# A change to a kernel

A Trainium2 kernel in raw Bass. Each change is traced through the code before it is run; then its result is given, and at the end why.

## The inputs

The reference program's inputs, by name, type and shape:

~~~text
x: float32 [4, 256, 256]
ctx_1024: float32 [4, 256, 128]
fside_BxSx2_0: float32 [4, 256, 2]
g_xattn: float32 [2]
g_ffn: float32 [2]
L0_xattn_in_proj_w: float32 [256, 128]
L0_xattn_conv_w: float32 [256, 1, 4]
L0_xattn_conv_b: float32 [256]
L0_xattn_x_proj_w: float32 [40, 256]
L0_xattn_dt_proj_w: float32 [256, 8]
L0_xattn_dt_proj_b: float32 [256]
L0_xattn_A_log: float32 [256, 16]
L0_xattn_D: float32 [256]
L0_ffn_gate_w: float32 [8, 256]
L0_ffn_gate_proj: float32 [8, 176, 256]
L0_ffn_up_proj: float32 [8, 176, 256]
L0_ffn_down_proj: float32 [8, 256, 176]
L1_xattn_Wq: float32 [256, 256]
L1_xattn_Wkv: float32 [128, 512]
L1_xattn_Wout: float32 [256, 256]
L1_xattn_bout: float32 [256]
L1_ffn_W_gate: float32 [16, 256]
L1_ffn_W_qkv: float32 [768, 256]
~~~

## The kernel

This version passes the check below. Parts that the changes do not touch are left out, as marked.

~~~python
from contextlib import ExitStack
import concourse.bass as bass
from concourse import mybir
F32 = mybir.dt.float32
BF16 = mybir.dt.bfloat16
I32 = mybir.dt.int32
ALU = mybir.AluOpType
ACT = mybir.ActivationFunctionType
AX = mybir.AxisListType
P = 128
B, L, C = 4, 256, 256
T = B * L // P
NT = B * L
# ... lines 14 to 16 left out
E, FD = 8, 176
NF = E * FD // P
H1, D1 = 32, 8
H2, D2 = 16, 16
# ... lines 21 to 27 left out
RING = 4
BCR = 3
UNITS = 2 * B
PAIRS = NS // 2
SCANS = B * PAIRS
# ... lines 33 to 35 left out
ROWS1 = 9 * D1
# ... lines 37 to 39 left out
def flamingo_program(nc, d, out):
    ctx = ExitStack()
    with ctx:
        def sb(name, shape, dt=F32):
            return ctx.enter_context(nc.sbuf_tensor(name, shape, dt))
        sems = {}
        def S(name):
            if name not in sems:
                sems[name] = ctx.enter_context(nc.semaphore(name))
            return sems[name]
# ... lines 50 to 59 left out
        tg = sb("tg", [P, 4])
# ... lines 61 to 67 left out
        ident = sb("ident", [P, P])
# ... lines 69 to 77 left out
        wqkv = heads_w[:, 0:6 * C].rearrange("p (k c) -> p k c", k=2)
        wout = heads_w[:, 6 * C:8 * C].rearrange("p (k c) -> p k c", k=2)
# ... lines 80 to 84 left out
        vaug = vflat[:, 0:T * H1 * V1].rearrange("p (t h e) -> p t h e", t=T, h=H1)
# ... lines 86 to 93 left out
        def at(o, shape, dt=F32, rows=P, row0=0):
            n = 1
            for s in shape:
                n *= s
            w = n if dt != BF16 else n // 2
            assert 0 <= o and o + w <= AREA
            a = area[row0:row0 + rows, o:o + w]
            if dt != F32:
                a = a.bitcast(dt)
            if len(shape) == 2:
                a = a.rearrange("p (a b) -> p a b", a=shape[0])
            elif len(shape) == 3:
                a = a.rearrange("p (a b c) -> p a b c", a=shape[0], b=shape[1])
            return a
        BCAT = 4 * 2048
        DBU = BCAT + BCR * 1024
        WEIGHTS = DBU + 2048
        DOWN = WEIGHTS + 2 * 2816
# ... lines 112 to 127 left out
        ctxT = at(o, [NT]); o += NT
# ... lines 129 to 144 left out
        gate_up_w = at(WEIGHTS, [4 * NF, P])
        downT = at(DOWN, [NF, C])
        hid = at(HID, [NF, 512])
        sg = at(0, [2, L]); ab = at(2 * L, [L])
        PAIR = 2 * 16 * 256 // 2
        slot_at = [BCAT, PAIR, WEIGHTS, 0]
# ... lines 151 to 162 stand in the diff
                return at(3 * L + L * f, [L])
            if q:
# ... lines 165 to 173 left out
        mrow = sb("mrow", [48, 2, 256], BF16)
        rec = sb("rec", [P, T, 16])
# ... lines 176 to 178 left out
        qr, osb, attn = k1T, k2T, xn
# ... lines 180 to 188 left out
        fin = sinT[:, 0:2 * C].rearrange("p (a b) -> p a b", a=2)
        psum = ctx.enter_context(nc.psum_tensor("psum", [P, 8, 512], F32))
        def bank(i, n=1):
            return psum[:, i:i + n, :].rearrange("p a b -> p (a b)")
        def state(i):
            return bank(2 * (i % 2), 2)
# ... lines 195 to 197 left out
        def batch_of(u):
            return 2 * (u // 4) + u % 2
# ... lines 200 to 218 stand in the diff
                return 4 * prob_of[s - 1] + 3 if s - 1 in prob_of else None
            return 4 * prob_of[s] + i // 2 - 1 if i % 2 == 0 and s in prob_of else None
        def half_at(s):
# ... lines 222 to 227 stand in the diff
            return 6 + (NF * q + NF - 1) % 2
        def tw_group(f):
            return f // 4
        tw_groups = [[f for f in range(NF) if f // 4 == n] for n in range(3)]
# ... lines 232 to 237 left out
        def _(sp):
            def load(dst, name, s):
                sp.dma_start(dst, d[name]).then_inc(S(s), 16)
# ... lines 241 to 251 left out
            for n, name in enumerate(("gateT", "upT")):
                for k in range(2):
                    sp.dma_start(gate_up_w.rearrange("p (f n k) c -> p f n k c", n=2, k=2)[:, :, n, k, :],
                                 d[name][:, k, :].rearrange("p (f c) -> p f c", f=NF)).then_inc(S("ld_moe"), 16)
# ... lines 256 to 259 left out
            def load_b(i):
# ... lines 261 to 263 left out
                if i >= BCR:
                    sp.wait_ge(S("dBu_ready"), i - BCR + 1)
                sp.dma_start(Bs[i % BCR], bcd[q][0, n:n + 2, :].unsqueeze(0).to_broadcast([P, 2, L]))\
                  .then_inc(S(f"b_slot{i % BCR}"), 16)
            def load_c(i):
                q, n = i // PAIRS, 2 * (i % PAIRS)
                if i >= BCR:
                    sp.wait_ge(S("prod_ready"), i - BCR + 1)
                sp.dma_start(Cs[i % BCR], bcd[q][1, n:n + 2, :].unsqueeze(0).to_broadcast([P, 2, L]))\
                  .then_inc(S(f"c_slot{i % BCR}"), 16)
# ... lines 274 to 280 stand in the diff
                for f in tw_groups[n]:
                    for e, p0, p1 in experts_of(f):
                        sp.dma_start(tw_tile(q, f)[p0:p1, :], twd[q][e].unsqueeze(0).to_broadcast([p1 - p0, L]))\
# ... lines 284 to 290 left out
            store_bc(0)
            for i in range(BCR):
# ... lines 293 to 306 stand in the diff
                q, n = (i - 15) // PAIRS, (i - 15) % PAIRS
                if i >= 15 and n < 3:
# ... lines 309 to 311 left out
                if i == SCANS - 1:
                    store_k(0)
                if i == 20:
                    sp.wait_ge(S("hid_ready"), NF)
                    sp.dma_start(bout[:, :], d["bout"].to_broadcast([P, C])).then_inc(S("ld_bout"), 16)
                    load(wq1[:, :, :], "wq1", "ld_late")
# ... lines 318 to 324 left out
            def load_k(u):
                k, b = 16 * half_of(u), batch_of(u)
                sp.dma_start(ks[u % RING][0:ROWS1, :, :],
                             kd.rearrange("h c a e t -> (c a e) h t")[:, k:k + 16, L * b:L * b + L])\
                  .then_inc(S(f"k_slot{u % RING}"), 16)
            def load_q(u):
                k, b = 16 * half_of(u), batch_of(u)
                for c in range(3):
                    sp.dma_start(qs[u % RING][24 * c:24 * c + 24, :, :],
                                 qd.rearrange("h a e t -> (a e) h t")[:, k:k + 16, L * b:L * b + L])\
                      .then_inc(S(f"q_slot{u % RING}"), 16)
            def first_k(u):
                sp.dma_start(ks[u][ROWS1:ROWS1 + 3, :, :], d["ones3"]).then_inc(S(f"k_slot{u}"), 16)
                load_k(u)
            def store_q(half, k):
                for c in range(3):
# ... lines 341 to 375 stand in the diff
                    sp.wait_ge(S("logit"), 16 * (u - LAG + 1))
                    load_k(u + LAG)
# ... lines 378 to 386 stand in the diff
                for k in range(2):
                    for c, name in enumerate(("q2_high", "q2_mid", "q2_low")):
# ... lines 389 to 392 left out
            def load_q2(b):
                rows_of = q2d.rearrange("h a e t -> (a e) h t")[:, :, L * b:L * b + L]
                for r, n in ((0, 48), (48, 48), (96, 32)):
                    sp.dma_start(qs2[b][r:r + n, :, :], rows_of[0:n]).then_inc(S(f"q_slot{b}"), 16)
# ... lines 397 to 405 stand in the diff
                    sp.wait_ge(S("lt"), 8 * (b + RING + 1))
                    load_q2(b)
                for b in (2 * half, 2 * half + 1):
                    load_m2(b)
            for t in range(T // 2):
                sp.wait_ge(S("fin_ready"), t + 1)
# ... lines 412 to 414 left out
        def _(pe):
# ... lines 416 to 421 left out
            def x_dbl(half):
                pe.wait_ge(S("u_ready"), 2 * half + 2)
                for k in range(2):
                    m = pe.matmul(psum[0:40, 4 + half, :].rearrange("p (b l) -> p b l", b=2), xproj[:, k, 64:104],
                                  uh[half][:, :, L * k:L * k + L], start=(k == 0), stop=(k == 1))
                m.then_inc(S("xdbl"), 1)
            def dt_pre(half):
                pe.wait_ge(S("xd_copied"), half + 1)
                for k in range(2):
                    pe.matmul(bank(6 + k), dtw[:, P * k:P * k + P], xd[32:40, half, :],
                              start=True, stop=True).then_inc(S("dtpre"), 1)
# ... lines 433 to 438 stand in the diff
                if j >= 2:
                    pe.wait_ge(S("aux_read"), j - 1)
                if j < 8:
                    k, c = j // 2 % 2, j % 2
                    m = pe.matmul(o, (wk1, wk2)[j // 4][:, P * k:P * k + P], ctxT[:, HT * c:HT * c + HT],
                                  start=True, stop=True)
# ... lines 445 to 460 stand in the diff
                for n in range(2):
                    m = pe.matmul(bank(y_bank(i // PAIRS)), ident[:, :], prod[i % 2][:, 512 * n:512 * n + 512],
                                  start=False, stop=(n == 1 and i % PAIRS == PAIRS - 1), skip_group_check=True)
                m.then_inc(S("y_sum"), 1)
            def add_input(q):
                for k in range(2):
                    pe.matmul(bank(y_bank(q))[:, L * k:L * k + L], diagD[:, k, :], u[q][:, k, :],
                              start=(k == 0), stop=False, skip_group_check=True)
            def turn_y(q):
                pe.wait_ge(S("y_gated"), q + 1)
                for t in range(2):
                    for k in range(2):
                        m = pe.transpose(psum[:, y_bank(q), C * t + P * k:C * t + P * k + P],
                                         yT[:, k, P * (2 * q + t):P * (2 * q + t) + P], ident[:, :])
                m.then_inc(S("y_turned"), 1)
            def turn_first(q):
                pe.wait_ge(S("x1"), q + 1)
                for k in range(2):
                    for t in range(2 * q, 2 * q + 2):
                        if k == 0:
                            pe.wait_ge(S("xn1"), t + 1)
                        m = pe.transpose(psum[:, y_bank(q), L * k + P * (t % 2):L * k + P * (t % 2) + P],
                                         xn[:, t, P * k:P * k + P], ident[:, :])
# ... lines 484 to 514 stand in the diff
                        pe.wait_ge(S(ready), t + 1)
                    m = pe.transpose(psum[:, at, P * (t % 4):P * (t % 4) + P], xn[:, t, P * k:P * k + P], ident[:, :])
                m.then_inc(S(turned), 1)
            def router(q):
                pe.wait_ge(S("n1_out"), q + 1)
                for t in range(2 * q, 2 * q + 2):
                    for k in range(2):
                        m = pe.matmul(psum[:, y_bank(q), E * (t % 2):E * (t % 2) + E], xnT[:, k, P * t:P * t + P],
                                      wg8[:, k, :], start=(k == 0), stop=(k == 1))
                m.then_inc(S("router"), 1)
            def turn_weights(q):
                pe.wait_ge(S("tw_ready"), q + 1)
                for t in range(2 * q, 2 * q + 2):
                    m = pe.transpose(psum[0:E, y_bank(q), L + P * (t % 2):L + P * (t % 2) + P], rl[:, t, :], ident[:, :])
# ... lines 529 to 534 stand in the diff
                    pe.wait_ge(S("x2"), q)
                for n in range(2):
                    for k in range(2):
                        m = pe.matmul(psum[:, 6 + g % 2, L * n:L * n + L], gate_up_w[:, 4 * f + 2 * n + k, :],
                                      xnT[:, k, L * q:L * q + L], start=(k == 0), stop=(k == 1))
                m.then_inc(S("gate_up"), 1)
# ... lines 541 to 546 stand in the diff
                    if f == 5 and q < 3:
                        (turn_y, turn_first)[t](q + 1)
# ... lines 549 to 551 left out
                    if t == 0:
                        pe.wait_ge(S("hid_ready"), NF * q + f + 1)
                    m = pe.matmul(psum[:, down_bank(q), C * t:C * t + C],
                                  hid[:, f, L * (q % 2) + P * t:L * (q % 2) + P * t + P], downT[:, f, :],
                                  start=(f == 0), stop=(f == NF - 1))
                if t:
                    m.then_inc(S("down"), 1)
            def maxima(n):
# ... lines 560 to 564 left out
                (maxima1(u, i, jj) if u < UNITS else maxima2(u - UNITS, i, jj)).then_inc(S("logit"), 1)
            def ready1(u):
                pe.wait_ge(S(f"k_slot{u % RING}"), 16 + 16 * (u // RING + 1))
                pe.wait_ge(S(f"q_slot{u % RING}"), 48 * (u // RING + 1))
            def maxima1(u, i, jj):
                qt, g = i // 4, i % 4
# ... lines 571 to 591 left out
            pe.wait_ge(S("ld_down"), 16)
# ... lines 593 to 622 left out
            pe.wait_ge(S("prod_ready"), SCANS)
            router(3)
            for f in range(NF):
                if f == TURN_W:
                    turn_weights(3)
                gate_up(3, f)
                if f < 2:
                    q_half(0, f, 1, 2 + f)
                if f >= MAX0:
                    for n in range(2 * (f - MAX0), 2 * (f - MAX0) + 2):
# ... lines 633 to 639 stand in the diff
                if G:
                    pe.wait_ge(S("o_copied"), G)
                for kt in range(2):
                    q0 = P * kt if u >= UNITS else 0
                    for j in range(4):
                        v = values1(G, kt, j) if u < UNITS else va2[:, 2 * (u - UNITS) + kt, :]
                        m = pe.matmul(psum[32 * j:32 * j + 32, 6, q0:256], v,
# ... lines 647 to 650 left out
            def turn_values(s, u, qt):
                pe.wait_ge(S("o_copied"), 4 * u + 4)
                pe.wait_ge(S("m_copied"), {9: 8, 10: 8 + qt, 12: 10, 13: 11, 14: 12, 15: 12}.get(s, s))
                if u or qt:
                    pe.wait_ge(S("o_norm"), 2 * u + qt)
                for g in range(4):
# ... lines 657 to 662 stand in the diff
                elif s == LAG + 1:
                    pe.wait_ge(S("q_out"), 8)
                else:
                    pe.wait_ge(S("o_norm"), {10: 15, 11: 16, 12: 18, 13: 20}.get(s, 2 * (s - LAG - 1)))
                if s == 7:
                    pe.wait_ge(S("a_out0"), 2)
                if s == 8:
                    pe.wait_ge(S("x3"), 2)
                if s == 11:
                    pe.wait_ge(S("a_out1"), 2)
                turn_m(u, 7)
# ... lines 674 to 695 left out
            def turn_keys(half, at):
                pe.wait_ge(S("kt_ready"), half + 1)
                for t in range(4):
                    pe.transpose(psum[:, at, P * t:P * t + P], kt[half][:, t, 0:P], ident[:, :])
                    m = pe.transpose(psum[0:19, at + 1, P * t:P * t + P], kt[half][:, t, P:P + 19], ident[:, :])
                m.then_inc(S("ks_turned"), 1)
            def side(s, i):
                half, p = side_place(s, i)
                if (s, i) in ((6, 6), (10, 5)):
                    pe.wait_ge(S("o_norm"), 8 * (half_at(s) + 1))
                    turn_half(half_at(s), 0, 7, None, "a_turned")
                if (s, i) in ((6, 7), (10, 6)):
# ... lines 708 to 713 stand in the diff
                if (s, i) == (7, 7):
                    pe.wait_ge(S("x3"), 1)
# ... lines 716 to 721 left out
                if p == 2:
                    pe.wait_ge(S("max"), 16 * (UNITS + 2 * half))
# ... lines 724 to 745 left out
                if 0 <= job < 6:
                    if job == 0:
                        pe.wait_ge(S("m_copied"), 2)
# ... lines 749 to 758 left out
            def probs1(u, g, kt, at):
                for j in range(4):
                    m = pe.matmul(psum[:, at + j // 2, 256 * (j % 2):256 * (j % 2) + 256],
                                  ks[u % RING][0:ROWS1 + 3, 4 * g + j, P * kt:P * kt + P],
                                  qs[u % RING][0:ROWS1 + 3, 4 * g + j, :], start=True, stop=True)
                return m
            def values1(G, kt, j):
# ... lines 766 to 772 stand in the diff
                n = P * (qt + 1)
                o = psum[:, jj, 0:2 * n]
                for j in range(2):
                    h = 4 * g + 2 * jj + j
                    pe.matmul(o[:, n * j:n * j + n], qs2[b][:, h, P * qt:P * qt + P],
# ... lines 778 to 794 left out
            for s in STEPS:
                now = prob_of.get(s)
                for i in range(8):
# ... lines 798 to 801 left out
                    if (s, i) in turn_at:
                        turn_maxima(s, turn_at[s, i])
                    if now is not None:
                        n = 8 * now + i
                        if i == 0:
                            pe.wait_ge(S(f"m_slot{now % RING}"), m_loaded(now))
                        if n >= 2:
                            pe.wait_ge(S("prob"), n - 1)
                        if now < UNITS:
                            m = probs1(now, i // 2, i % 2, 2 + 2 * (i % 2))
# ... lines 812 to 823 stand in the diff
            q, p2, count = qr[:, k, hs], tmpq_of[half][:, k, :], 3 * half
            def done(ins, c):
# ... lines 826 to 848 left out
        def _(act):
            chain = [0]
            def link(ins):
                chain[0] += 1
                ins.then_inc(S("act_chain"), 1)
                act.wait_ge(S("act_chain"), chain[0])
# ... lines 855 to 859 left out
            def turned_out(half, k, at):
                act.wait_ge(S("n2_turned"), 2 * half + k + 1)
                act.activation(xnT[:, k, 512 * half:512 * half + 512], bank(at), ACT.Copy).then_inc(S("n2_out"), 1)
            def q_out(half, n, k, at):
# ... lines 864 to 867 left out
                act.activation(dst, bank(at), ACT.Copy).then_inc(S("q_out"), 1)
            def m_out(u, at):
                act.wait_ge(S("m_turned"), u + 1)
                if u >= 2:
                    act.wait_ge(S(f"m_slot{(u - 2) % RING}"), m_loaded(u - 2))
                act.activation(mrow[:, u % 2, :], psum[0:48, at, 0:256], ACT.Copy).then_inc(S("m_copied"), 1)
            def load(dst, name, s):
                act.dma_start(dst, d[name]).then_inc(S(s), 16)
# ... lines 876 to 898 left out
            def xd_out(half):
                act.wait_ge(S("xdbl"), half + 1)
                act.activation(xd[:, half, :], psum[0:40, 4 + half, :], ACT.Copy).then_inc(S("xd_copied"), 1)
            def softplus_in(half, k, s):
                act.wait_ge(S("dtpre"), 2 * half + k + 1)
                pre = bank(6 + k).rearrange("p (b l) -> p b l", b=2)
                act.activation(s, pre, ACT.Abs, bias=dtb[:, k:k + 1]).then_inc(S("dtpre_read"), 1)
                act.activation(dth[half][:, :, L * k:L * k + L], pre, ACT.Relu, bias=dtb[:, k:k + 1])\
                   .then_inc(S("dtpre_read"), 1)
# ... lines 908 to 916 left out
            act.wait_ge(S("dtpre_read"), 4)
# ... lines 918 to 920 left out
            act.wait_ge(S("vaug_ones"), 1)
# ... lines 922 to 939 left out
            def decay(i):
                q, p = i // PAIRS, i % PAIRS
                if i % (2 * PAIRS) == 0:
                    act.wait_ge(S("w_ready"), q // 2 + 1)
                if i >= 2:
                    act.wait_ge(S("prod_ready"), i - 1)
                act.activation(state(i).rearrange("p (a l) -> p a l", l=L)[:, :, 0], consts[:, 0:4], ACT.Copy, scale=0.0)
                for n in range(2):
                    for k in range(2):
                        m = act.activation(bank(2 * (i % 2) + n)[:, L * k + 1:L * k + L], dt[q][:, k, 1:L], ACT.Exp,
                                           scale=negA[:, k, 2 * p + n:2 * p + n + 1])
                m.then_inc(S("dA_ready"), 1)
            def aux_out(j):
                o = bank(6 + j % 2)
                act.wait_ge(S("aux_done"), j + 1)
                cs = slice(512 * (j % 2), 512 * (j % 2) + 512)
                if j < 8:
                    m = act.activation((k1T, k2T)[j // 4][:, j // 2 % 2, cs], o, ACT.Copy)
                elif j < 10:
# ... lines 959 to 977 stand in the diff
                act.activation(ssp, ssp if n else esp, ACT.Copy, scale=scale, bias=add).then_inc(S("series_add"), 1)
            for i in range(PAIRS - 1):
                decay(i + 2)
# ... lines 981 to 985 left out
                if i == 2:
                    act.wait_ge(S("dtpre_read"), 8)
# ... lines 988 to 1013 left out
            def n1_out(q):
                act.wait_ge(S("n1_turned"), q + 1)
                act.activation(xnT[:, :, L * q:L * q + L], bank(y_bank(q)).rearrange("p (k t) -> p k t", k=2),
                               ACT.Copy).then_inc(S("n1_out"), 1)
            def second_weight(q):
                act.wait_ge(S("m_diff"), q + 1)
                hs = slice(2 * q, 2 * q + 2)
                act.activation(th[:, hs], wb[:, hs], ACT.Tanh, scale=0.5).then_inc(S("th_ready"), 1)
            def weights_out(q):
# ... lines 1023 to 1028 stand in the diff
                k, c = n % 2, n // 2
                act.wait_ge(S("k_sum"), n + 1)
                act.activation(parts[:, c, k, :], k1T[:, k, :], ACT.Copy).then_inc(S("k_parts"), 1)
            def step(q, f):
                g = NF * q + f
                act.wait_ge(S("gate_up"), g + 1)
                if g >= 2:
                    act.wait_ge(S("gu_done"), g - 1)
                gate = bank(6 + g % 2)[:, 0:L]
                if q < 3:
                    m = act.activation(sg[:, g % 2, :], gate, ACT.Tanh, scale=0.5)
                else:
# ... lines 1041 to 1057 stand in the diff
                act.preload_act_table_set(EXP_TANH)
                for f in range(NF):
                    if f == TURN_W:
# ... lines 1061 to 1064 left out
                    if f in unit_after and PAIRS * (q + 1) + unit_after[f] + 1 < SCANS:
                        i = PAIRS * (q + 1) + unit_after[f] + 1
                        decay(i)
# ... lines 1068 to 1107 left out
            m_out(0, 5)
            rstd_half(1)
            def gate_exp(half):
                act.wait_ge(S("gdiff"), half + 1)
                hs = slice(4 * half, 4 * half + 4)
                act.activation(gt[:, hs, :], gt[:, hs, :], ACT.Exp).then_inc(S("gexp"), 1)
            def keys_out(half, at):
# ... lines 1115 to 1121 stand in the diff
            def q2_high(half, k, at):
                if k == 0:
                    act.wait_ge(S("q_stored"), 96 * (half + 1))
                act.wait_ge(S("q2_proj"), 2 * half + k + 1)
                act.activation(parts[:, 0, k, 512 * half:512 * half + 512], bank(at), ACT.Copy)\
# ... lines 1127 to 1147 left out
            for s in STEPS:
                now = prob_of.get(s)
                for i in range(8):
                    if (s, i) in turn_at:
                        m_out(turn_at[s, i], 7)
                    if now is not None:
                        n, g, kt = 8 * now + i, 4 * now + i // 2, i % 2
                        act.wait_ge(S("lt"), n + 1)
                        if g >= 2:
                            act.wait_ge(S("o_sum"), g - 1)
                        wide = 512 - 256 * kt if now >= UNITS else 512
# ... lines 1159 to 1164 stand in the diff
                        if G >= 8 and G % 4 == 0:
                            act.wait_ge(S("o_turned"), 2 * (G // 4 - 1))
                        act.activation(osb[:, G // 4 % 2, 256 * (G % 4):256 * (G % 4) + 256], psum[:, 6, 0:256],
                                       ACT.Copy).then_inc(S("o_copied"), 1)
                    side(s, i)
        @block.gpsimd
        def _(pool):
            chain = [0]
            def link(ins):
                chain[0] += 1
                ins.then_inc(S("pool_chain"), 1)
# ... lines 1176 to 1181 stand in the diff
                for i in range(2):
                    last = pool.tensor_scalar(a4[:, :, s, :, i], pos, 10000.0 ** (-i / 2), 0.0, ALU.mult, ALU.add)
            link(last)
            for s in range(2):
                c8 = slice(4 * s, 4 * s + 4)
                last = pool.tensor_scalar(rnd[:, :, c8], ang[:, :, c8], 1.0 / 6.283185307179586,
                                          0.25 if s == 0 else 0.0, ALU.mult, ALU.add)
            link(last)
            link(pool.tensor_scalar(rnd, rnd, 1.0, ROUND, ALU.mult, ALU.add))
            link(pool.tensor_scalar(rnd, rnd, ROUND, 1.0, ALU.subtract, ALU.mult))
            for part in (TWO_PI_HI, TWO_PI_LO):
# ... lines 1193 to 1205 left out
            def feed(i):
# ... lines 1207 to 1210 left out
                pool.wait_ge(S(f"b_slot{i % BCR}"), 16 * (i // BCR + 1))
# ... lines 1212 to 1224 left out
            def rope_keys(i):
# ... lines 1226 to 1228 left out
                if n == 0:
                    pool.wait_ge(S("aux_read"), 14)
# ... lines 1231 to 1234 left out
                elif n < 6:
                    k = n - 4
                    pool.tensor_tensor(k1T[:, k, :], k1T[:, k, :], k2T[:, k, :], ALU.add).then_inc(S("k_sum"), 1)
# ... lines 1238 to 1316 left out
        def _(v):
            chain = [0]
            def link(ins):
                chain[0] += 1
                ins.then_inc(S("dve_chain"), 1)
                v.wait_ge(S("dve_chain"), chain[0])
# ... lines 1323 to 1339 left out
            link(m)
            for t in range(T):
# ... lines 1342 to 1347 stand in the diff
            link(v.scalar_tensor_tensor(s, s, -0.25, e, ALU.add, ALU.mult))
            link(v.scalar_tensor_tensor(s, s, 1.0 / 3.0, e, ALU.add, ALU.mult))
# ... lines 1350 to 1353 left out
            link(v.scalar_tensor_tensor(s, s, -0.5, e, ALU.add, ALU.mult))
            link(v.scalar_tensor_tensor(s, s, 1.0, e, ALU.add, ALU.mult))
            v.wait_ge(S("ln_ready"), 1)
            link(v.copy_predicated(wh[0], f0, s))
            link(v.tensor_tensor(dth[0], dth[0], wh[0], ALU.add))
# ... lines 1359 to 1361 left out
            v.tensor_tensor(dBu[0], w[0].unsqueeze(1).to_broadcast([P, 2, 2, L]),
                            Bs[0].unsqueeze(2).to_broadcast([P, 2, 2, L]), ALU.mult).then_inc(S("dBu_ready"), 1)
            def unit(i):
                v.wait_ge(S("dA_ready"), i + 1)
                v.wait_ge(S("dBu_ready"), i + 1)
                v.tensor_tensor_scan(state(i), state(i), dBu[i % 2].rearrange("p n k t -> p (n k t)"), 0.0, ALU.mult, ALU.add).then_inc(S("scanned"), 1)
                v.wait_ge(S("scanned"), i + 1)
                v.wait_ge(S(f"c_slot{i % BCR}"), 16 * (i // BCR + 1))
                if i >= 2:
                    v.wait_ge(S("y_sum"), i - 1)
# ... lines 1372 to 1375 left out
            def take_y(q):
                v.wait_ge(S("y_sum"), PAIRS * (q + 1))
# ... lines 1378 to 1380 left out
            def first_norm(q):
# ... lines 1382 to 1384 left out
                v.scalar_tensor_tensor(xs, bank(y_bank(q)), tg[:, 0:1], xs, ALU.mult, ALU.add).then_inc(S("x1"), 1)
# ... lines 1386 to 1392 left out
            def second_residual(q):
                xs = x[:, 2 * q:2 * q + 2, :].rearrange("p a b -> p (a b)")
                v.wait_ge(S("down"), q + 1)
                v.scalar_tensor_tensor(xs, bank(down_bank(q)), tg[:, 2:3], xs, ALU.mult, ALU.add).then_inc(S("x2"), 1)
# ... lines 1397 to 1426 left out
            def maxima(n):
                u, i, jj = n // 16, n % 16 // 2, n % 2
                qt, g = i // 4, i % 4
# ... lines 1430 to 1451 left out
            def weights_of_two(q):
# ... lines 1453 to 1455 left out
                part = 0.25 if q < 3 else 0.5
# ... lines 1457 to 1463 left out
            def gated(q, f):
# ... lines 1465 to 1470 left out
                if q < 3:
                    if g:
                        v.wait_ge(S("gu_done"), g)
                    v.scalar_tensor_tensor(ab, sg[:, g % 2, :], 1.0, gate, ALU.add, ALU.mult).then_inc(S("a_done"), 1)
# ... lines 1475 to 1532 left out
            def finish1(u, qt):
                t, k = 2 * batch_of(u) + qt, half_of(u)
                v.wait_ge(S("o_turned"), 2 * u + qt + 1)
                o = bank(7).rearrange("p (h e) -> p h e", e=32)
                link(v.reciprocal(rec[:, t, :], o[:, :, D1]))
                v.tensor_tensor(attn[:, t, P * k:P * k + P].rearrange("p (h e) -> p h e", e=D1), o[:, :, 0:D1],
                                rec[:, t, :].unsqueeze(2).to_broadcast([P, 16, D1]), ALU.mult)\
                 .then_inc(S("o_norm"), 1)
# ... lines 1541 to 1554 left out
            def q2_rest(half, k, at):
                hs = slice(512 * half, 512 * half + 512)
                v.wait_ge(S("q2_high"), 2 * half + k + 1)
                v.tensor_tensor(qr[:, k, hs], bank(at), parts[:, 0, k, hs], ALU.subtract).then_inc(S("q2_read"), 1)
# ... lines 1559 to 1569 left out
            def key_stack(half):
# ... lines 1571 to 1573 left out
                for c in range(3):
# ... lines 1575 to 1579 left out
                    for a in range(3):
                        r = D2 * (3 * c + a)
                        v.tensor_copy(kt[half][:, :, r:r + D2], src)
# ... lines 1583 to 1588 stand in the diff
                half, p = side_place(s, i)
                if (s, i) in ((7, 6), (7, 7)):
# ... lines 1591 to 1603 left out
                if p in (5, 6):
                    for n in range(2):
# ... lines 1606 to 1611 stand in the diff
                o = bank(7).rearrange("p (h e) -> p h e", e=32)
                link(v.reciprocal(rec[:, t, :], o[:, :, D2]))
                f = fin[:, t % 2, :]
                v.tensor_tensor(f.rearrange("p (h e) -> p h e", e=D2), o[:, :, 0:D2],
                                rec[:, t, :].unsqueeze(2).to_broadcast([P, H2, D2]), ALU.mult)\
                 .then_inc(S("o_norm"), 1)
                v.wait_ge(S("o_norm"), 2 * UNITS + t + 1)
# ... lines 1619 to 1629 stand in the diff
def kernel(**inputs):
    import ml_dtypes
# ... lines 1632 to 1637 left out
    def rows(w_t, k=2):
# ... lines 1639 to 1678 left out
        for part in range(3):
# ... lines 1680 to 1705 left out
~~~

## The check

Each version is built for the chip and then run in the instruction-level simulator with its race detector on. The run must end, and the outputs must be finite and agree with the reference within bounds. A version can fail by a data race, a semaphore race, a deadlock, NaN or inf, wrong values, a read of memory that it has not written, or a refusal by the build. The simulator fills memory that was never written with NaN and refuses most reads of bytes that still belong to an earlier tile.

## Change 1, to the kernel above

~~~diff
--- before.py
+++ after.py
@@ -151,12 +151,12 @@
         assert BCAT + PAIR <= WEIGHTS
         Pb = [at(WEIGHTS + PAIR + 1024 * n, [4 * 256]) for n in range(4)]
         assert WEIGHTS + PAIR + 4096 <= HID
-        qs = [at(n, [16, 256], BF16) for n in slot_at]
-        ks = [at(n + 2048, [16, 256], BF16) for n in slot_at]
+        qs = [at(n + 2048 * (s == 2), [16, 256], BF16) for s, n in enumerate(slot_at)]
+        ks = [at(n + 2048 * (s != 2), [16, 256], BF16) for s, n in enumerate(slot_at)]
         qs2 = [at(n, [H2, 256], BF16) for n in slot_at]
-        qx2 = [at(n + 2048, [H2, 256], BF16, rows=19) for n in slot_at]
+        qx2 = [at(n + 2048, [H2, 256], BF16, rows=ROWS1 + 3) for n in slot_at]
         ks2 = sb("ks2", [P, NT], BF16)
-        kx2 = sb("kx2", [19, NT], BF16)
+        kx2 = sb("kx2", [ROWS1 + 3, NT], BF16)
         twT = kx2[0:8, :].bitcast(F32)
         def tw_tile(q, f):
             if f < 5:
@@ -200,19 +200,21 @@
         def half_of(u):
             return u // 2 % 2
         def m_loaded(u):
-            return 48 * (u // RING + 1)
+            return 16 * (u // RING + 1)
         ctx_jobs_of = {2: (0,), 3: (1,), 4: (2, 3), 5: (4, 5), 6: (6, 7), 7: (8, 9)}
+        value_bank = (0, 6, 7, 4)
         unit_after = {1: 2, 2: 3, 4: 4, 5: 5, 7: 6, 8: 7}
         maxima_at = {(v, i): range(16 * v + 2 * i, 16 * v + 2 * i + 2) for v in range(LAG, UNITS) for i in range(8)}
-        for v, s, i0, counts in ((8, 9, 4, (4,) * 4), (9, 10, 0, (2,) * 8), (10, 12, 3, (4,) * 4),
+        for v, s, i0, counts in ((8, 9, 5, (4,) * 4), (9, 10, 1, (2,) * 6 + (4,)), (10, 12, 3, (4,) * 4),
                                  (11, 13, 0, (6, 4, 4, 2))):
             for c in range(len(counts)):
                 n = 16 * v + sum(counts[:c])
-                maxima_at[s, i0 + c] = range(n, n + counts[c])
+                maxima_at[s + (i0 + c) // 8, (i0 + c) % 8] = range(n, n + counts[c])
         prob_of = {s: s - LAG for s in range(LAG, UNITS + LAG)}
         prob_of.update({11: 8, 12: 9, 13: 10, 14: 11})
         turn_at = {(v + 1, 1): v for v in range(1, UNITS)}
-        turn_at.update({(10, 4): 8, (11, 1): 9, (12, 7): 10, (13, 6): 11})
+        turn_at.update({(10, 4): 8, (11, 1): 9, (13, 6): 11})
+        turn_late = {(12, 7): 10}
         STEPS = range(LAG, 16)
         def value_at(s, i):
             if i == 0:
@@ -222,6 +224,8 @@
             return 0 if s < 8 else 1
         def side_place(s, i):
             return (0, 8 * (s - 8) + i - 1) if s < 11 else (1, 8 * (s - 11) + i)
+        def values_of(n):
+            return vaug[:, 2 * n:2 * n + 2, :, 0:D1]
         def y_bank(q):
             return 4 + q % 2
         def down_bank(q):
@@ -274,7 +278,8 @@
             def store_tw(q):
                 sp.wait_ge(S("twT_ready"), q + 1)
                 sp.dma_start(twd[q], twT[:, L * (q % 2):L * (q % 2) + L]).then_inc(S("tw_stored"), 16)
-                sp.wait_ge(S("tw_stored"), 16 * (q + 1))
+                if q < 3:
+                    sp.wait_ge(S("tw_stored"), 16 * (q + 1))
             def load_tw(q, n):
                 if q:
                     sp.wait_ge(S("hid_ready"), NF * q)
@@ -293,14 +298,18 @@
                 load_b(i)
                 load_c(i)
             load_b(BCR)
+            load_c(BCR)
             store_bc(1)
-            load(downT, "downT", "ld_down")
             late = ((rank8[:, :], "rank8"), (wg8[:, :, :], "wg8"), (rank16[:, :], "rank16"), (wg16[:, :, :], "wg16"),
                     (identb[:, :], "identb"),
                     (maskA[:, :, :], "maskA"), (maskB[:, :, :], "maskB"))
             for i in range(BCR + 1, SCANS):
                 load_b(i)
-                load_c(i - 1)
+                if i > BCR + 1:
+                    load_c(i - 1)
+                if i - BCR - 1 < NF:
+                    f = i - BCR - 1
+                    sp.dma_start(downT[:, f, :], d["downT"][:, f, :]).then_inc(S("ld_down"), 16)
                 for n in (2 * (i - BCR - 1), 2 * (i - BCR - 1) + 1):
                     if n < len(late):
                         load(*late[n], "ld_late")
@@ -341,35 +350,38 @@
                     sp.wait_ge(S(f"q_parts{k}"), 3 * half + c + 1)
                     sp.dma_start(qd[16 * k:16 * k + 16, c, :, 512 * half:512 * half + 512],
                                  parts[:, c, k, 512 * half:512 * half + 512]).then_inc(S("q_stored"), 16)
+            def q_stored(half, k):
                 sp.wait_ge(S("q_stored"), 48 * (2 * half + k + 1))
             def load_m(u):
                 sp.wait_ge(S("m_copied"), u + 1)
-                for c in range(3):
-                    sp.dma_start(qs[u % RING][ROWS1 + c:ROWS1 + 1 + c, :, :], mrow[16 * c:16 * c + 16, u % 2, :])\
-                      .then_inc(S(f"m_slot{u % RING}"), 16)
+                sp.dma_start(qs[u % RING][ROWS1:ROWS1 + 3, :, :], mrow[:, u % 2, :])\
+                  .then_inc(S(f"m_slot{u % RING}"), 16)
             sp.wait_ge(S("prod_ready"), SCANS)
             first_k(0)
+            store_q(0, 0)
+            q_stored(0, 0)
+            load_q(0)
             sp.wait_ge(S("y_gated"), 4)
             first_k(1)
-            store_q(0, 0)
-            load_q(0)
             load_q(1)
             store_tw(3)
+            store_q(0, 1)
+            sp.wait_ge(S("tw_stored"), 64)
             for n in range(3):
                 load_tw(3, n)
-            sp.wait_ge(S("y_sum"), SCANS)
-            load(wqkv, "wqkv", "ld_heads")
-            load(wout, "wout", "ld_heads")
-            store_q(0, 1)
             sp.wait_ge(S("gate_up"), 3 * NF + 4)
+            first_k(2)
+            q_stored(0, 1)
+            sp.wait_ge(S("gate_up"), 3 * NF + 8)
             load_q(2)
-            sp.wait_ge(S("gate_up"), 3 * NF + 8)
-            first_k(2)
             load_m(0)
             sp.wait_ge(S("hid_ready"), 4 * NF)
             first_k(3)
             load_q(3)
             load_m(1)
+            sp.wait_ge(S("y_sum"), SCANS)
+            load(wqkv, "wqkv", "ld_heads")
+            load(wout, "wout", "ld_heads")
             for u in range(LAG, UNITS):
                 if u + LAG < UNITS:
                     sp.wait_ge(S("lt"), 8 * (u - LAG + 1))
@@ -378,9 +390,11 @@
                     if u == LAG:
                         load_m(u)
                         store_q(1, 0)
+                        q_stored(1, 0)
                     load_q(u + LAG)
                     if u == LAG:
                         store_q(1, 1)
+                        q_stored(1, 1)
                 if u > LAG:
                     load_m(u)
             def store_q2(half):
@@ -397,9 +411,7 @@
                 sp.dma_start(qx2[b][0:16, :, :], rows_of[32:48]).then_inc(S(f"q_slot{b}"), 16)
             def load_m2(b):
                 sp.wait_ge(S("m_copied"), UNITS + b + 1)
-                for c in range(3):
-                    sp.dma_start(qx2[b][16 + c:17 + c, :, :], mrow[16 * c:16 * c + 16, b % 2, :])\
-                      .then_inc(S(f"m_slot{b}"), 16)
+                sp.dma_start(qx2[b][16:19, :, :], mrow[:, b % 2, :]).then_inc(S(f"m_slot{b}"), 16)
             for half in range(2):
                 store_q2(half)
                 for b in (2 * half, 2 * half + 1):
@@ -433,6 +445,17 @@
             pe.wait_ge(S("ld_small"), 16 * 8)
             x_dbl(0)
             dt_pre(0)
+            def ctx_values(n):
+                for t in range(2 * n, 2 * n + 2):
+                    m = pe.matmul(psum[:, value_bank[n], C * (t % 2):C * (t % 2) + C], ctxT[:, P * t:P * t + P], wv,
+                                  start=True, stop=True)
+                m.then_inc(S("values"), 1)
+            pe.wait_ge(S("ld_kv"), 16 * 6)
+            ctx_values(0)
+            pe.wait_ge(S("dtpre_read"), 4)
+            ctx_values(1)
+            ctx_values(2)
+            ctx_values(3)
             x_dbl(1)
             def ctx_job(j):
                 o = bank(6 + j % 2)
@@ -445,16 +468,11 @@
                 elif j < 10:
                     for t in range(4 * (j - 8), 4 * (j - 8) + 4):
                         m = pe.transpose(psum[0:8, 6 + j % 2, P * (t % 4):P * (t % 4) + P], trig[:, t, :], ident[:, :])
-                elif j < 14:
+                else:
                     if j == 10:
                         pe.wait_ge(S("aux_read"), 10)
                     c = j % 2
                     m = pe.matmul(o, ecs[:, (j - 10) // 2, :], csT[:, 512 * c:512 * c + 512], start=True, stop=True)
-                else:
-                    for t in range(2 * (j - 14), 2 * (j - 14) + 2):
-                        m = pe.matmul(psum[:, 6 + j % 2, C * (t % 2):C * (t % 2) + C],
-                                      ctxT[:, P * t:P * t + P],
-                                      wv, start=True, stop=True)
                 m.then_inc(S("aux_done"), 1)
             def add_state(i):
                 pe.wait_ge(S("prod_ready"), i + 1)
@@ -484,31 +502,28 @@
                 m.then_inc(S("n1_turned"), 1)
             pe.wait_ge(S("ld_kv"), 16 * 6)
             pe.wait_ge(S("diagD_ready"), 1)
+            pe.wait_ge(S("values_read"), 1)
             add_input(0)
             pe.wait_ge(S("trig_ready"), 1)
             for i in range(PAIRS):
                 if i >= 1:
                     add_state(i - 1)
                 if i == 1:
+                    pe.wait_ge(S("values_read"), 3)
                     dt_pre(1)
                 if i == 2:
                     pe.wait_ge(S("dtpre_read"), 8)
                 for j in ctx_jobs_of.get(i, ()):
                     ctx_job(j)
             add_state(PAIRS - 1)
-            for j in (10, 11):
-                ctx_job(j)
+            ctx_job(10)
             turn_y(0)
-            for j in (12, 13):
-                ctx_job(j)
+            ctx_job(11)
+            ctx_job(12)
             add_input(1)
-            for j in (14, 15):
-                ctx_job(j)
+            ctx_job(13)
             turn_first(0)
-            for j in (16, 17):
-                ctx_job(j)
             pe.wait_ge(S("ld_late"), 16 * 7)
-            pe.wait_ge(S("aux_read"), 18)
             def turn_half(half, k, at, ready="xn2", turned="n2_turned"):
                 for t in range(4 * half, 4 * half + 4):
                     if k == 0 and ready:
@@ -529,6 +544,8 @@
                 m.then_inc(S("tw_turned"), 1)
             def gate_up(q, f):
                 g = NF * q + f
+                if g == 0:
+                    pe.wait_ge(S("aux_read"), 14)
                 if g >= 2:
                     pe.wait_ge(S("gu_done"), g - 1)
                 if q and f == 1:
@@ -541,6 +558,8 @@
             def down(q, t):
                 if t == 0:
                     pe.wait_ge(S("gu_done"), NF * (q + 1))
+                    if q == 0:
+                        pe.wait_ge(S("ld_down"), 16 * NF)
                 for f in range(NF):
                     if q == 3 and 0 < f < 9:
                         early_maxima(15 + 8 * t + f)
@@ -633,7 +652,6 @@
                         early_maxima(n)
             for t in range(2):
                 down(3, t)
-            pe.wait_ge(S("ld_heads"), 32)
             def weighed_values(G):
                 u = G // 4
                 pe.wait_ge(S("prob"), 2 * G + 2)
@@ -657,6 +675,17 @@
                     m = pe.transpose(psum[:, 7, P * g:P * g + P], osb[:, u % 2, 256 * g + P * qt:256 * g + P * qt + P],
                                      ident[:, :])
                 m.then_inc(S("o_turned"), 1)
+            def turn_last(part):
+                g0, g1 = ((0, 3), (3, 4))[part]
+                pe.wait_ge(S("o_copied"), 4 * (UNITS + 3) + g1)
+                if part == 0:
+                    pe.wait_ge(S("o_norm"), 2 * UNITS + 6)
+                    pe.wait_ge(S("m_copied"), 12)
+                for qt in range(2):
+                    for g in range(g0, g1):
+                        m = pe.transpose(psum[:, (7, 0)[qt], P * g:P * g + P],
+                                         osb[:, 1, 256 * g + P * qt:256 * g + P * qt + P], ident[:, :])
+                    m.then_inc(S("last_turned"), 1)
             def turn_maxima(s, u):
                 if s == LAG:
                     pe.wait_ge(S("x2"), 4)
@@ -708,6 +737,7 @@
                     pe.wait_ge(S(f"a_out{half_at(s)}"), 1)
                     turn_half(half_at(s), 1, 7, None, "a_turned")
                 if (s, i) == (7, 6):
+                    pe.wait_ge(S("ld_heads"), 32)
                     pe.wait_ge(S("o_norm"), 10)
                     pe.wait_ge(S("a_out0"), 2)
                     project(0, 0, 7)
@@ -766,7 +796,8 @@
                 h = (2 * batch_of(G // 4) + kt) * H1 + 16 * half_of(G // 4) + 4 * (G % 4) + j
                 return vflat[:, V1 * h:V1 * h + 32]
             def ready2(b):
-                pe.wait_ge(S("ks_out"), 2 * (b // 2) + 2)
+                pe.wait_ge(S("ks_out"), b // 2 + 1)
+                pe.wait_ge(S("kx_out"), b // 2 + 1)
                 pe.wait_ge(S(f"q_slot{b}"), 48 * (UNITS // RING) + 64)
             def maxima2(b, i, jj):
                 qt, g = i // 4, i % 4
@@ -812,12 +843,18 @@
                         else:
                             m = probs2(now - UNITS, i // 2, i % 2, 2 + 2 * (i % 2))
                         m.then_inc(S("lt"), 1)
+                    if (s, i) in turn_late:
+                        turn_maxima(s, turn_late[s, i])
                     for n in turns[ahead:]:
                         maxima(n)
                     if value_at(s, i) is not None:
                         weighed_values(value_at(s, i))
-                    if i in (2, 4) and s - 1 in prob_of:
+                    if i in (2, 4) and s - 1 in prob_of and s < 15:
                         turn_values(s, prob_of[s - 1], i // 2 - 1)
+                    if (s, i) == (14, 7):
+                        turn_last(0)
+                    if (s, i) == (15, 0):
+                        turn_last(1)
                     side(s, i)
         def rotate_step(eng, step, half, k, n):
             hs = slice(512 * half, 512 * half + 512)
@@ -959,19 +996,20 @@
                     if j == 8:
                         act.wait_ge(S("bc_stored"), 32)
                     m = act.activation(csT[:, cs], psum[0:8, 6 + j % 2, :], ACT.Copy)
-                elif j < 14:
+                else:
                     m = act.activation((cosT, sinT)[(j - 10) // 2][:, cs], o, ACT.Copy)
-                else:
-                    t = 2 * (j - 14)
-                    m = act.activation(vaug[:, t:t + 2, :, 0:D1], o.rearrange("p (t h e) -> p t h e", t=2, h=H1),
-                                       ACT.Copy)
                 m.then_inc(S("aux_read"), 1)
-            decay(0)
-            decay(1)
             act.wait_ge(S("ld_kv"), 16 * 6)
             for k in range(2):
                 m = act.activation(diagD[:, k, :], ident[:, :], ACT.Copy, scale=Dp[:, k:k + 1])
             m.then_inc(S("diagD_ready"), 1)
+            act.wait_ge(S("value0_read"), 1)
+            decay(0)
+            decay(1)
+            for n in (3, 1, 2):
+                act.wait_ge(S("values"), n + 1)
+                act.activation(values_of(n), bank(value_bank[n]).rearrange("p (t h e) -> p t h e", t=2, h=H1),
+                               ACT.Copy).then_inc(S("values_read"), 1)
             def series_add(n):
                 act.wait_ge(S("series"), n)
                 scale, add = ((0.2, -0.25), (1.0, 1.0 / 3.0), (1.0, -0.5), (1.0, 1.0))[n]
@@ -1023,6 +1061,8 @@
                 act.wait_ge(S("tw_turned"), q + 1)
                 if q >= 2:
                     act.wait_ge(S("tw_stored"), 16 * (q - 1))
+                if q == 0:
+                    act.wait_ge(S("kx_zero"), 1)
                 act.activation(twT[:, L * (q % 2):L * (q % 2) + L], psum[0:E, y_bank(q), L:2 * L], ACT.Copy)\
                    .then_inc(S("twT_ready"), 1)
             def key_cast(n):
@@ -1041,17 +1081,13 @@
                     m = act.activation(sg[:, g % 2, :], gate, ACT.Silu)
                 m.then_inc(S("silu_done"), 1)
             decay(PAIRS + 1)
-            for j in (10, 11):
-                aux_out(j)
-            for j in (12, 13):
-                aux_out(j)
+            aux_out(10)
+            aux_out(11)
             rstd_first(0)
             normalise(0)
-            for j in (14, 15):
-                aux_out(j)
+            aux_out(12)
             n1_out(0)
-            for j in (16, 17):
-                aux_out(j)
+            aux_out(13)
             series_add(2)
             decay(PAIRS + 2)
             for q in range(3):
@@ -1115,7 +1151,6 @@
                 act.wait_ge(S("ks_turned"), half + 1)
                 hs = slice(512 * half, 512 * half + 512)
                 act.activation(ks2[:, hs], bank(at), ACT.Copy).then_inc(S("ks_out"), 1)
-                act.activation(kx2[:, hs], psum[0:19, at + 1, :], ACT.Copy).then_inc(S("ks_out"), 1)
             def half_out(half, k, at, turned, done):
                 act.wait_ge(S(turned), 2 * half + k + 1)
                 act.activation(xnT[:, k, 512 * half:512 * half + 512], bank(at), ACT.Copy).then_inc(S(done), 1)
@@ -1159,6 +1194,8 @@
                         act.activation(Pb[2 * (g % 2) + kt][:, 0:2 * wide].rearrange("p (a b) -> p a b", a=2),
                                        psum[:, 2 + 2 * kt:4 + 2 * kt, 0:wide], ACT.Exp,
                                        scale=float(D1 if now < UNITS else D2) ** -0.5).then_inc(S("prob"), 1)
+                    if (s, i) in turn_late:
+                        m_out(turn_late[s, i], 7)
                     G = value_at(s, i)
                     if G is not None:
                         act.wait_ge(S("o_sum"), G + 1)
@@ -1176,6 +1213,7 @@
                 pool.wait_ge(S("pool_chain"), chain[0])
             pool.memset(small_c[:, :], SMALL)
             pool.memset(vflat[:, :], 1.0).then_inc(S("vaug_ones"), 1)
+            pool.memset(kx2[:, :], 0.0).then_inc(S("kx_zero"), 1)
             pool.wait_ge(S("ld_kv"), 16 * 6)
             a4 = ang.rearrange("p t (s a i) -> p t s a i", s=2, a=2)
             for s in range(2):
@@ -1342,6 +1380,10 @@
                 m = v.bn_aggr(mv[:, t, :], stats[:, t, :])
             m.then_inc(S("mv0"), 1)
             convolve(1, 1)
+            v.wait_ge(S("values"), 1)
+            v.wait_ge(S("vaug_ones"), 1)
+            v.tensor_copy(values_of(0), bank(value_bank[0]).rearrange("p (t h e) -> p t h e", t=2, h=H1))\
+             .then_inc(S("value0_read"), 1)
             e, s = e0, s0
             v.wait_ge(S("exp_ready"), 1)
             link(v.tensor_scalar(s, e, 0.2, None, ALU.mult))
@@ -1583,6 +1625,9 @@
                     if c < 2:
                         link(v.tensor_tensor(key, key, kb[:, hs, :], ALU.subtract))
                 v.memset(kt[half][:, :, 144:147], 1.0).then_inc(S("kt_ready"), 1)
+            def keys_rest(half, at):
+                v.wait_ge(S("ks_turned"), half + 1)
+                v.tensor_copy(kx2[0:19, 512 * half:512 * half + 512], psum[0:19, at + 1, :]).then_inc(S("kx_out"), 1)
             def side(s, i):
                 if (s, i) == (LAG, 7):
                     rotate(v, link, 1, 0)
@@ -1606,6 +1651,8 @@
                         keys_values(4 * half + 2 * (p - 5) + n, n)
                 if p == 7:
                     key_stack(half)
+                if p == 9:
+                    keys_rest(half, 0)
             def finish2(b, qt):
                 t = 2 * b + qt
                 v.wait_ge(S("o_turned"), 2 * UNITS + t + 1)
@@ -1619,11 +1666,29 @@
                 m = v.scalar_tensor_tensor(x[:, t, :], f, tg[:, 3:4], x[:, t, :], ALU.mult, ALU.add)
                 if t % 2:
                     m.then_inc(S("fin_ready"), 1)
+            def finish_last(part):
+                h0, h1 = ((0, 12), (12, 16))[part]
+                for qt in range(2):
+                    t = 6 + qt
+                    cs = slice(D2 * h0, D2 * h1)
+                    v.wait_ge(S("last_turned"), 2 * part + qt + 1)
+                    o = bank((7, 0)[qt]).rearrange("p (h e) -> p h e", e=32)[:, h0:h1, :]
+                    link(v.reciprocal(rec[:, t, h0:h1], o[:, :, D2]))
+                    f = fin[:, t % 2, cs]
+                    link(v.tensor_tensor(f.rearrange("p (h e) -> p h e", e=D2), o[:, :, 0:D2],
+                                         rec[:, t, h0:h1].unsqueeze(2).to_broadcast([P, h1 - h0, D2]), ALU.mult))
+                    m = v.scalar_tensor_tensor(x[:, t, cs], f, tg[:, 3:4], x[:, t, cs], ALU.mult, ALU.add)
+                if part:
+                    m.then_inc(S("fin_ready"), 1)
             for s in STEPS:
                 for i in range(8):
                     for n in maxima_at.get((s, i), ()):
                         maxima(n)
-                    if i in (3, 5) and s - 1 in prob_of:
+                    if (s, i) == (14, 7):
+                        finish_last(0)
+                    if (s, i) == (15, 0):
+                        finish_last(1)
+                    if i in (3, 5) and s - 1 in prob_of and s < 15:
                         now, qt = prob_of[s - 1], (i - 3) // 2
                         (finish1(now, qt) if now < UNITS else finish2(now - UNITS, qt))
                     side(s, i)
~~~

### Trace

1. The hunks, in order.
 - Slot 2 of `qs`/`ks` swaps halves; `qx2` and `kx2` grow to 75 rows.
 - `m_loaded` counts 16 per round; `value_bank`, the `maxima_at` steps, `turn_late` and `values_of` change.
 - `store_tw(3)` loses its wait. `load_c(BCR)` moves up. The single `downT` load becomes 11 loads on `ld_down`.
 - `q_stored` is split out, `load_m`/`load_m2` become one DMA each, and the SP order changes.
 - `ctx_values` uses banks 0, 6, 7, 4 with `values`, `values_read` and `value0_read`. Jobs 14 to 17 go.
 - `gate_up` waits on `aux_read` 14; `down` waits on `ld_down` 16*NF; the `ld_heads` wait moves.
 - `turn_last`/`finish_last` use banks 7 and 0 with `last_turned`.
 - `ks_out`/`kx_out` split the key copies; `kx_zero` covers the memset of `kx2`.

2. Slot 2. `ks[2]` now starts at WEIGHTS and is 16*256/2 = 2048 words. `gate_up_w` takes 4*128 = 512 words per f, so the region holds f 0 to 3. `first_k(2)` follows `gate_up` >= 3*NF+4, after those reads. `qs[2]`, at WEIGHTS+2048, holds f 4 to 7 and `load_q(2)` follows 3*NF+8. `load_m(0)` writes `qs[0]`, and slot 2's maxima rows come later. Closed by the two `gate_up` waits.

3. `load_m`. The source `mrow[:, u % 2, :]` is 48x256 and the destination 3x16x256, so element order matches the three old pieces (row 16c+h to row c, head h). Increments per slot are 16 for u = 0, 4 and b = 0: 16, 32, 48. `m_loaded(8)` = 16*3 = 48. Counts agree.

4. `kx2` rows. Question: can rows 19 to 74 be NaN? GpSimd runs `pool.memset(kx2[:, :], 0.0)`. ACT writes `twT` only after `kx_zero` at q = 0, and the DVE writes rows 0 to 18 in `keys_rest` after `ks_turned`. The matching rows of `qx2[b]` hold rows of `ks[b]` (of `qs[2]` for b = 2), finite bf16 already loaded. Zero times finite is zero.

5. `keys_rest`. Half 0: p = 9 is (9, 2), and the maxima of v = 8 start at (9, 5). Half 1: p = 9 is (12, 1), and v = 10 starts at (12, 3). `ready2` waits for `ks_out` and `kx_out` at b//2+1, one increment each per half. ACT reads `bank(at)` and the DVE bank `at + 1`. The call of `turn_keys` is left out. With 16 maxima from (9, 5) in fours, v = 8 ends at (10, 0), before its turn at (10, 4); v = 9 ends at (10, 7), before (11, 1).

6. `ctx_values`. Value 0 goes to bank 0, read by the DVE after `values` >= 1 and `vaug_ones`; ACT's `decay(0)`, which writes banks 0 and 1, waits for `value0_read`. Banks 6 and 7 are written after `dtpre_read` >= 4. Bank 4 held `x_dbl(0)`, whose copy `dt_pre(0)` already awaited through `xd_copied`. ACT reads n = 3 first, so `values_read` >= 1 frees bank 4 for `add_input(0)`, and `values_read` >= 3 frees 6 and 7 for `dt_pre(1)`. Is there a cycle? `ctx_values(0)` needs `ld_kv` and PE work already done, and the DVE copy needs that and `vaug_ones`, so nothing loops.

7. Aux jobs. PE order is 10, `turn_y(0)`, 11, 12, `add_input(1)`, 13, `turn_first(0)`. Job 13 needs `aux_read` 12, which `aux_out(11)` gives before `normalise(0)`. ACT's `aux_out(12)` follows `normalise(0)`, which needs `turn_y(0)` and job 11 upstream. `n1_out(0)` needs `turn_first(0)`, issued after job 13. `gate_up` g = 0 waits for 14 before bank 6 is reused. It drains.

8. `downT`. The SP loop issues, for i = 4 to 14, `sp.dma_start(downT[:, f, :], d["downT"][:, f, :]).then_inc(S("ld_down"), 16)`, so `ld_down` climbs to 11*16 = 176. `down(0, 0)` waits for `16 * NF` = 176, the full total, which is sound. Is there another waiter? The unchanged PE line `pe.wait_ge(S("ld_down"), 16)` is in no hunk, so it remains, ahead of the quarter loop. In the old code one DMA gave 16, so 16 was the total.

9. Can other increments meet that wait? f = 0 is issued at i = 4, f = 1 at i = 5. Between them SP waits on `dBu_ready` (5-BCR+1 = 3) and `prod_ready` (for `load_c(4)`, 2). Nothing waits for the landing of f = 0. By the time PE reaches the old wait it has passed `add_state(7)`, so `prod_ready` is at least 8 and several `downT` loads may be in flight. Each is split over DMA engines that count separately: the Trainium skill's page DMA: Bandwidth & Descriptors says that two DMAs in flight on one semaphore can fill a count between them, and completion is not FIFO per issuing engine. So, looking at `ld_down` alone, 16 may come from f = 0, f = 1 or a mixture. Data would still be safe through the 176 wait.

10. Does anything hold f = 1 back until PE has passed the wait? f = 1 depends on the scan units 2 and 3, which run before PE gets past `add_state(PAIRS - 1)`; PE's old wait comes later. So f = 1 to f = 9 are not ordered after it. This is a semaphore race on every schedule. By contrast the `ld_late` wait of 16*7 covers a complete group, and `wq1` on that semaphore is issued only after `hid_ready` >= NF.

11. `q_stored`. `store_q(0, 0)` is followed by the 48 wait before `store_q(0, 1)` is issued, and 96 is awaited before `load_q(2)`. `store_tw(3)` is followed by `tw_stored` >= 64 before `load_tw(3, n)`. Both are complete counts.

12. `turn_last`. Part 0 at (14, 7) waits for `o_copied` 47 and `o_norm` 22; `finish2` has reached 16+6 = 22. Part 1 at (15, 0) waits only for `o_copied` 48, then transposes into columns 384 to 511 of bank 7. The DVE may still be reading columns 0 to 383 of bank 7 in `finish_last(0)`. No printed wait in part 1 names that read. The Trainium skill's PSUM page says a TensorE write and a VectorE read of one bank and quadrant at the same time collide, at disjoint columns as well. This is a second hazard, dependent on timing, at the very end of the run.

13. Weighing. The leftover wait on `ld_down` for 16 among eleven unordered loads is met early and is independent of timing; the bank 7 overlap comes last and is only possible. The forecast is a semaphore race reported on `ld_down`.

Verdict before the run: it fails with a semaphore race (chance of passing: 13 in 100).

### Result

The version failed with a data race.

~~~text
PsumBankConflict: PSUM bank conflict (core 0): PE WRITE(psum) and the earlier DVE READ(psum) both use PSUM bank 7, partitions 0-31, and nothing orders them: the earlier instruction is DVE instruction #660 and engine PE is only synchronized with DVE instructions through #657.
Prior Instruction I-6190 : DVE TensorTensor wait:S[dve_chain]>=127 out=[dt.float32@sinT_set:[[1024, 128], [1, 192]]] in=[dt.float32@psum_set+3584:[[4096, 128], [32, 12], [1, 16]], dt.float32@rec_set+96:[[128, 128], [1, 12], [0, 16]]] op=AluOpType.mult  update:S[dve_chain]++1
Current Instruction I-3221 :  PE Matmult wait:S[o_copied]>=48 out=[dt.float32@psum_set+3968:[[4096, 128], [1, 128]]] in=[dt.float32@ident_set:[[128, 128], [1, 128]], dt.float32@k2T_set+1792:[[2048, 128], [1, 128]]] start_tensor_calc=True stop_tensor_calc=True is_transpose=True tile_size=(128, 128) tile_position=(0, 0)  update:S[last_turned]++1
~~~

## Trying a fix

Step 12: PE I-3221 writes bank 7 at +3968 after only `o_copied` 48; DVE I-6190, part 0's multiply, still reads from +3584. Bank 0 has the same slip. A post-read `o_norm` increment covers both. Steps 8 to 10's redundant `ld_down` 16 wait goes too.

~~~diff
--- before.py
+++ after.py
@@ -609,5 +609,4 @@
                 maxima(n)
             pe.wait_ge(S("ld_moe"), 64)
-            pe.wait_ge(S("ld_down"), 16)
             for q in range(3):
                 router(q)
@@ -682,4 +681,6 @@
                     pe.wait_ge(S("o_norm"), 2 * UNITS + 6)
                     pe.wait_ge(S("m_copied"), 12)
+                else:
+                    pe.wait_ge(S("o_norm"), 2 * UNITS + 7)
                 for qt in range(2):
                     for g in range(g0, g1):
@@ -1681,4 +1682,6 @@
                 if part:
                     m.then_inc(S("fin_ready"), 1)
+                else:
+                    m.then_inc(S("o_norm"), 1)
             for s in STEPS:
                 for i in range(8):
~~~

`finish_last(0)` raises `o_norm` from 22 to 23 after linked reads of banks 7 and 0, and part 1 waits for 23. Part 0 waits for 22 first, so no cycle arises. `down(0, 0)` still waits for all 176 of `ld_down`. The remaining risks are a left-out use of either semaphore and a fault in the last few instructions; both look small beside a run that had nearly ended. Chance of passing: 88 in 100.

The patched version passed the check.

The pass confirms that ordering part 1 after `finish_last(0)` cures both banks, though it was not run on a chip. The single wait orders more than each bank needs: part 1 now waits for the reads of both banks and for the update of `x`, so its overlap with `finish_last(0)` is given up. Deleting the `ld_down` wait was not tested alone; the failing run had passed that wait unreported.

## Why change 1 failed

The rule is the PSUM page's: a TensorE write and a VectorE read of one bank and quadrant collide, disjoint columns included. Before the change, `turn_values` kept its reuse of bank 7 safe with `pe.wait_ge(S("o_norm"), 2 * u + qt)`. If the two overlap on a chip, the hardware raises `PSUM_COLLISION` and the read mostly returns wrong data.

The trace in hindsight. Step 12 found this fault in bank 7, but called it "dependent on timing", and step 13 called it "only possible". The checker reports a missing order, so the absent wait was enough to forecast it. The step also omitted bank 0 at qt 1.

Steps 9, 10 and 13 put first the leftover `pe.wait_ge(S("ld_down"), 16)`. The failing run went past that wait to the last block with no report on it, so "a semaphore race on every schedule" was too sure a forecast for this checker. What makes the checker accept it is not printed. The data are guarded by the wait for 176, as step 8 had noted, so an early release at 16 reads nothing in the printed code.

Step 10 is also off in its count: f = 1 follows `dBu_ready` 3 and `prod_ready` 2, as step 9 had it, so it does not depend on scan units 2 and 3 having finished.

To carry over. When one PSUM bank's evacuation is split into parts, check that the second part's TensorE write waits on the engine still reading the first part of that bank where the two share a 32-partition quadrant, whatever the columns. Here the checker reported the missing order itself, so such a gap should be forecast as a failure and not ranked as a matter of timing.
